# A change to a kernel

A Trainium2 kernel in raw Bass. Each change is traced through the code before it is run; then its result is given, and at the end why.

## The inputs

From the reference program:

~~~python
kernel_name = 'mk_early_fusion_d1_tok_img1024_r4_9262cf'
~~~

The reference program's inputs, by name, type and shape:

~~~text
x: float32 [32, 3, 96, 96]
txt: float32 [32, 77, 256]
L0_tok_ln1_g: float32 [768]
L0_tok_ln1_b: float32 [768]
L0_tok_W_proj: float32 [768, 256]
L0_tok_b_proj: float32 [256]
L0_tok_ln2_g: float32 [256]
L0_tok_ln2_b: float32 [256]
L0_tok_cls_token: float32 [1, 1, 256]
L0_tok_pos_emb: float32 [1, 37, 256]
L0_attn_ln_gamma: float32 [256]
L0_attn_ln_beta: float32 [256]
L0_attn_w_qkv: float32 [256, 3072]
L0_attn_w_out: float32 [1024, 256]
L0_ffn_gate_w: float32 [16, 256]
L0_ffn_gate_b: float32 [16]
L0_ffn_We1: float32 [16, 256, 128]
L0_ffn_be1: float32 [16, 128]
L0_ffn_We2: float32 [16, 128, 256]
L0_ffn_be2: float32 [16, 256]
L0_ffn_We3: float32 [16, 256, 128]
L0_ffn_be3: float32 [16, 128]
L0_ffn_ws1: float32 [256, 256]
L0_ffn_bs1: float32 [256]
L0_ffn_ws2: float32 [256, 256]
L0_ffn_bs2: float32 [256]
L0_ffn_ws3: float32 [256, 256]
L0_ffn_bs3: float32 [256]
~~~

## The kernel

This version passes the check below. Parts that the changes do not touch are left out, as marked.

~~~python
from contextlib import ExitStack
import concourse.bass as bass
from concourse import mybir
from concourse.alu_op_type import AluOpType as ALU
F32 = mybir.dt.float32
F16 = mybir.dt.float16
I32 = mybir.dt.int32
U32 = mybir.dt.uint32
ACT = mybir.ActivationFunctionType
AX = mybir.AxisListType
B, C, IMG, PATCH = 32, 3, 96, 16
SIDE = IMG // PATCH
NP = SIDE * SIDE
TXT = 77
N = NP + 1 + TXT
D = 256
KD = D // 128
HEADS, DH = 16, 64
HALF = DH // 2
QUADS = HEADS // 4
SCALE = DH ** -0.5
E, G4, EPG = 16, 4, 4
INTER = 128
SHC = 2
GB = 4
GROUPS = B // GB
GT = GB * N
HB = B // 2
PR = HB * SIDE
PCH = 2 * C
EPS = 1e-5
OC = HEADS * DH // 128
ROPES = 2
TABLES = 18
SPLIT = ((0, 0), (0, 1), (1, 0))
W_SCALE = 256.0
V_SCALE = 16.0
CHUNK = 1024
TS = 128
TOPK = 2
CAP = B * N + TS
TILES = (B * N * TOPK - E) // TS + E
ONE = D + E
IDS = ONE + 1
ROW = IDS + E
TRASH = TOPK * B * N
PLACES = 4
UNROLL = 4
BEHIND, WINDOW = 3, 6
COUNT_EXPERT, COUNT_BASE, COUNT_TILE, COUNT_TRASH, COUNT_DOWN, COUNT_FULL = 0, E, 2 * E, 2 * E + TILES, 2 * E + 2 * TILES, 3 * E + 2 * TILES
COUNTS = COUNT_FULL + -(-B * N // TS)
CHOSEN_STEP = 33
GATE_STEPS = CHOSEN_STEP + 7
PAD_STEPS = 3
TILE_STEPS = PAD_STEPS + 15
TABLE_STEPS = TILE_STEPS + 3 + 7
FAR = 1e30
class Signal:
    def __init__(self, nc, ctx, name, per_pass, start=1):
        self.name, self.per_pass, self.start, self.given = name, per_pass, start, 0
        self.sem = ctx.enter_context(nc.semaphore(name))
    def by(self, ins, count=1):
        self.given += count
        ins.then_inc(self.sem, count)
    def at(self, g, n):
        return g * self.per_pass + (n + self.start)
LATE_KEYS = [("rank",), ("cT",), ("y", "b", 0), ("y", "b", 1)]
def pe_bank_schedule():
    turns, uses = {}, [0] * 8
    def put(key, bank):
        turns[key] = (bank, uses[bank])
        uses[bank] += 1
    def values(b):
        for n in range(2):
            put(("v", b, n), 2 * b + n)
    def scores(b):
        for r in range(4):
            put(("s", b, r), r)
# ... lines 79 to 98 left out
    def hidden(key, pair):
        put((key, 1), 2 * pair)
        put((key, 3), 2 * pair + 1)
# ... lines 102 to 116 left out
    def per_bank(belongs):
        return [sum(bank == i and belongs(key) for key, (bank, _) in turns.items()) for i in range(8)]
    count = per_bank(lambda key: key[0] in ("xT", "qk") or key[0] == "v" and key[1] < 3), per_bank(lambda key: key in LATE_KEYS)
    return turns, uses, *count
def early_fusion_program(nc, a, out, zscr, hrows, xrows, yrows):
    TURN, USES, AHEAD, LATE = pe_bank_schedule()
    ctx = ExitStack()
    with ctx:
        def sb(name, shape, dt=F32):
            return ctx.enter_context(nc.sbuf_tensor(name, shape, dt))
        def sem(name):
            return ctx.enter_context(nc.semaphore(name))
        signals = []
        def signal(name, per_pass, start=1):
            signals.append(Signal(nc, ctx, name, per_pass, start))
            return signals[-1]
# ... lines 133 to 150 left out
        counts = sb("counts", [128, COUNTS])
        before = sb("before", [N, N])
        ones = sb("ones", [128, 128])
        minus_half = sb("minus_half", [128, 2 * SIDE])
        g1T = sb("g1T", [128, PCH])
# ... lines 156 to 170 left out
        few = sb("few", [128, 8, GB, G4])
        chosen = sb("chosen", [128, GB, E])
        next_row = sb("next_row", [128, E])
        number = sb("number", [128, GB + 2])
# ... lines 175 to 183 left out
        def view(space, at, p, shape):
            size = 1
            for s in shape:
                size *= s
            flat = space[0:p, at:at + size]
            names = " ".join(f"d{i}" for i in range(len(shape)))
            return flat.rearrange(f"p ({names}) -> p {names}", **{f"d{i}": s for i, s in enumerate(shape)})
        at = 0
        def place(space, p, shape):
            nonlocal at
            size = 1
            for n in shape:
                size *= n
            at += size
            return view(space, at - size, p, shape)
# ... lines 199 to 210 left out
        W_COLUMNS = at
        at = 0
        def parts(shape):
            nonlocal at
            size = 1
            for n in shape:
                size *= n
            at += size
            names = " ".join(f"d{i}" for i in range(len(shape)))
            return w_parts[:, :, at - size:at].rearrange(f"p x ({names}) -> p x {names}", **{f"d{i}": n for i, n in enumerate(shape)})
# ... lines 221 to 251 left out
        IMGF = C * PATCH * IMG
        img = [view(s, 0, PR, [C, PATCH, SIDE, PATCH]) for s in (qk_space, vp_space)]
        PF = C * PATCH * PATCH
# ... lines 255 to 263 left out
        ps = ctx.enter_context(nc.psum_tensor("ps", [128, 8, 512], F32))
# ... lines 265 to 287 left out
        for k in "af":
            parts = 1 if k == "a" else 2
            ln[k] = {n: signal(f"{k}_{n}", c, c if k == "a" else 1)
                     for n, c in (("stats", GB), ("mv", GB), ("ve", parts), ("rstd", parts), ("norm", GB))}
        a_v1, a_v2, a_v3, a_r2, a_r12 = (signal(n, 1, 1) for n in ("a_v1", "a_v2", "a_v3", "a_r2", "a_r12"))
# ... lines 293 to 310 left out
        scattered = signal("scattered", 16 * TOPK * GB, 0)
# ... lines 312 to 325 left out
        def bank_value(s, g, key, n):
            bank, turn = TURN[key]
            value = s[bank].at(g, turn + n)
            if isinstance(g, int) and g == -1:
                value += LATE[bank]
            if isinstance(g, int) and g == GROUPS - 1 and key in LATE_KEYS:
                value -= AHEAD[bank]
            return value
        def await_full(eng, g, key):
            bank = TURN[key][0]
            eng.wait_ge(full[bank].sem, bank_value(full, g, key, 1))
            return bank
        def await_taken(eng, g, key):
            bank = TURN[key][0]
            eng.wait_ge(taken[bank].sem, bank_value(taken, g, key, 1))
        def claim(g, key):
            bank = TURN[key][0]
            value = bank_value(taken, g, key, 0)
            if not (isinstance(value, int) and value == 0):
                nc.tensor.wait_ge(taken[bank].sem, value)
            return bank
        def images(g):
            return bass.ds(g * GB, GB) if not isinstance(g, int) else slice(g * GB, (g + 1) * GB)
        def passes(eng, body):
            with eng.Fori(0, GROUPS - 1) as g:
                body(g, True)
            body(GROUPS - 1, False)
        def tiles(eng, step, lag):
            for t in range(2 * UNROLL):
                step(lambda n, t=t: t - n, lambda n, t=t: (t - n) // UNROLL + 1, t % UNROLL)
            with eng.Fori(0, TILES // UNROLL - 2) as i:
                for k in range(UNROLL):
                    step(lambda n, k=k: i * UNROLL + (2 * UNROLL + k - n), lambda n, k=k: i + ((2 * UNROLL + k - n) // UNROLL + 1), k)
            for t in range(TILES, TILES + lag):
                step(lambda n, t=t: t - n, lambda n, t=t: (t - n) // UNROLL + 1, t % UNROLL)
        def pad_lists(eng, half):
            eng.wait_ge(tables_step, PAD_STEPS)
            with eng.Fori(0, E // 2) as e:
                row = eng.value_load(pad_row[0:1, bass.ds(e + half * (E // 2), 1)], min_val=0, max_val=E * CAP - TS)
                eng.dma_start(xrows[bass.ds(row, TS), :], pad_rows).then_inc(pads_out, 16)
        def experts_around(eng, at):
            t = at(0)
            window = windows[0:1, t // UNROLL:t // UNROLL + 1] if isinstance(t, int) else windows[0:1, bass.ds(t // UNROLL, 1)]
            return eng.value_load(window, min_val=0, max_val=E ** WINDOW - 1)
        def expert_at(eng, window, k, n):
            return eng.snap((window >> (4 * (k - n + BEHIND))) & (E - 1), min_val=0, max_val=E - 1)
        def live(t):
            return not isinstance(t, int) or 0 <= t < TILES
        def passed(eng, s, t):
            if not isinstance(t, int) or t >= 0:
                eng.wait_ge(s, t + 1)
        def moved_tile(eng, s, k, turn):
            if not isinstance(turn, int) or turn > 0:
                eng.wait_ge(s[k % UNROLL], turn * 16)
        block = ctx.enter_context(nc.Block())
        def load_images(eng, half):
            for i in range(HB):
                eng.dma_start(img[half][i * SIDE:(i + 1) * SIDE, :, :, :, :].rearrange("h c p w q -> h c (p w q)"),
                              a["x"][half * HB + i].rearrange("c (h p) w -> h c (p w)", p=PATCH)).then_inc(img_in[half], 16)
        @block.sync
        def _(sp):
# ... lines 387 to 401 left out
            for t, name in ((lngT, "L0_attn_ln_gamma"), (lnbT, "L0_attn_ln_beta"), (bs1T, "L0_ffn_bs1"), (bs3T, "L0_ffn_bs3")):
                sp.dma_start(t[:, :], a[name].rearrange("(c k) -> k c", k=128), allow_slow_non_contiguous=True).then_inc(tables_in, 16)
            sp.dma_start(counts[:, :], a["counts"].partition_broadcast(128)).then_inc(tables_in, 16)
            sp.dma_start(next_row[:, :], a["counts"][COUNT_BASE:COUNT_BASE + E].partition_broadcast(128)).then_inc(tables_in, 16)
            sp.dma_start(before[:, :], a["before"]).then_inc(tables_in, 16)
            sp.dma_start(number[:, :], a["number"]).then_inc(tables_in, 16)
            for c in range(KD):
                sp.dma_start(gwT[:, c, :], a["L0_ffn_gate_w"][:, c * 128:(c + 1) * 128].rearrange("e k -> k e"),
                              allow_slow_non_contiguous=True).then_inc(tables_in, 16)
            sp.dma_start(be2s[0:E, :], a["L0_ffn_be2"]).then_inc(tables_in, 16)
            sp.dma_start(be2s[E:E + 1, :], a["L0_ffn_bs2"].unsqueeze(0)).then_inc(tables_in, 16)
# ... lines 413 to 417 left out
            def store_image_tokens(half):
                sp.dma_start(zscr[half * HB:(half + 1) * HB, :, :].rearrange("b (h w) d -> (b h) w d", w=SIDE), z[half]).then_inc(z_out[half], 16)
# ... lines 420 to 422 left out
            def load_tokens(g, src):
                sp.dma_start(h[0:NP, :, :], zscr[src, :, :].rearrange("b n d -> n b d")).then_inc(h_in, 16)
                sp.dma_start(h[NP:NP + 1, :, :], a["L0_tok_cls_token"][0, :, :].unsqueeze(1).to_broadcast([1, GB, D])).then_inc(h_in, 16)
                sp.dma_start(h[NP + 1:N, :, :], a["txt"][src, :, :].rearrange("b n d -> n b d")).then_inc(h_in, 16)
            def restack(g):
                for j in range(QUADS):
                    for half in range(2):
                        sp.wait_ge(rope_sum.sem, rope_sum.at(g, 2 * (2 * j + 1) + half + 1))
                        for r in range(4):
                            to = (r % 2) * DH + half * HALF
                            restacked[j % ROPES].by(sp.dma_start(qkr[to:to + HALF, :, 2 * j + r // 2, :],
                                                                 rotated[HALF * r:HALF * (r + 1), j % ROPES, :, half, :]), 16)
# ... lines 435 to 444 left out
            def body(g, prepare):
                if prepare:
                    await_taken(sp, g, ("wo", GB - 1))
                    load_tokens(g, bass.ds((g + 1) * GB, GB))
                    restack(g)
# ... lines 450 to 454 left out
            def step(at, turn, k):
                t = at(0)
                if live(t):
                    row = sp.value_load(tile_row[0:1, t:t + 1] if isinstance(t, int) else tile_row[0:1, bass.ds(t, 1)],
                                        min_val=0, max_val=E * CAP - TS)
                    passed(sp, e_turned, at(UNROLL))
                    passed(sp, e_wid_done, at(UNROLL))
                    sp.dma_start(e_rows[:, k, :], xrows[bass.ds(row, TS), :]).then_inc(e_rows_in[k], 16)
            tiles(sp, step, 0)
            def load_results(t):
                sp.dma_start(f_y[t % PLACES][0:N, :, :, :].rearrange("n b c d -> n b (c d)"),
                             yrows[t * TOPK * GT:(t + 1) * TOPK * GT, :].rearrange("(b n c) d -> n b (c d)", b=GB, c=TOPK)).then_inc(f_in[t % PLACES], 16)
# ... lines 467 to 478 left out
        def _(pool):
# ... lines 480 to 483 left out
            nc.gpsimd.memset(minus_half[:, :], -0.5).then_inc(consts, 1)
            nc.gpsimd.memset(ones[:, :], 1.0).then_inc(consts, 1)
            pool.wait_ge(consts, 2)
            def tokenizer_power(ve_sem, rstd_sem, half, k):
                pool.wait_ge(ve_sem, half + 1)
                q = 2 * half + k
                nc.gpsimd.tensor_tensor(tok_small[:, q, 1, :], tok_small[:, q, 0, :], minus_half[0:PR, 0:SIDE],
                                        ALU.pow).then_inc(rstd_sem, 1)
            tokenizer_power(p_ve, p_rstd, 0, 0)
            tokenizer_power(p_ve, p_rstd, 1, 0)
            def split_low(i):
                pool.wait_ge(w_high, i + 1)
                cols = slice(i * CHUNK, (i + 1) * CHUNK)
                nc.gpsimd.tensor_tensor(w_parts[:, 1, cols], w13_space[:, cols], w_parts[:, 0, cols], ALU.subtract).then_inc(w_low, 1)
# ... lines 498 to 501 left out
            def power(g, k, src, dst, wait, done, images=(0, GB), part=0):
                pool.wait_ge(wait.sem, wait.at(g, part + 1))
                lo, hi = images
                done.by(nc.gpsimd.tensor_tensor(ln_small[0:N, k, dst, lo:hi], ln_small[0:N, k, src, lo:hi],
                                                minus_half[0:N, lo:hi], ALU.pow))
            def prepare_next(g):
                power(g, 0, 0, 1, ln["a"]["ve"], ln["a"]["rstd"])
                power(g, 0, 4, 5, a_v3, a_r2)
            def rotate(g, tiles_of_heads):
                for i in tiles_of_heads:
                    j, which = divmod(i, 2)
                    t, other = rotated[:, j % ROPES, which, :, :], product[:, i % 2, :, :]
                    pool.wait_ge(rope_mul.sem, rope_mul.at(g, 2 * i + 2))
                    rope_sum.by(nc.gpsimd.tensor_tensor(t[:, 0, :], t[:, 0, :], other[:, 0, :], ALU.subtract))
                    for half in range(2):
                        await_taken(pool, g, ("qk", i, half))
                    rope_sum.by(nc.gpsimd.tensor_tensor(t[:, 1, :], other[:, 1, :], t[:, 1, :], ALU.add))
# ... lines 519 to 538 left out
            def step(at, turn, k):
                t = at(3)
                if live(t):
                    passed(pool, e_y_done, t)
                    passed(pool, e_id_done, t)
                    pool.sem_inc(carrier, 1)
                    j = (k - 3) % UNROLL
                    pool.indirect_dma_start(yrows, bass.IndirectOffsetOnAxis(e_id[:, j:j + 1], 0), e_y[:, j, :], None).then_inc(e_stored[j], 16)
            tiles(pool, step, 3)
        @block.scalar
        def _(act):
# ... lines 550 to 554 left out
            for t, name in ((g1T, "L0_tok_ln1_g"), (b1T, "L0_tok_ln1_b")):
                for c in range(C):
                    act.dma_start(t[:, 2 * c:2 * c + 2], a[name].rearrange("(k q c) -> q c k", k=2, c=C)[:, c, :],
                                  allow_slow_non_contiguous=True).then_inc(tok_in, 16)
            for t, name in ((bproj, "L0_tok_b_proj"), (g2, "L0_tok_ln2_g"), (b2, "L0_tok_ln2_b")):
                act.dma_start(t, a[name].partition_broadcast(PR)).then_inc(tok_in, 16)
            act.wait_ge(tok_in, 16 * 9)
            for t in range(2 * SIDE):
# ... lines 563 to 570 left out
                if 0 <= i < W_COLUMNS // CHUNK:
                    act.wait_ge(*((wqk_in, 16 * 8) if i * CHUNK < KD * 4 * HEADS * HALF else
                                  (wv_in, 16) if i * CHUNK < KD * 4 * HEADS * HALF + KD * HEADS * DH else (wout_in, 16)))
                    cols = slice(i * CHUNK, (i + 1) * CHUNK)
                    nc.scalar.activation(w13_space[:, cols], w13_space[:, cols], ACT.Copy, scale=W_SCALE).then_inc(w_scaled, 1)
# ... lines 576 to 578 left out
            def prepare_next(g):
                for kc in range(KD):
                    bank = await_full(act, g, ("xT", kc))
                    taken[bank].by(nc.scalar.activation(xT32[:, kc, :], ps[:, bank, 0:GT], ACT.Identity,
                                                        scale=lngT[:, kc:kc + 1], bias=lnbT[:, kc:kc + 1]))
                for kc in range(KD):
                    await_taken(act, g, ("xT", kc))
                    x_high.by(nc.scalar.copy(xT[:, 0, kc, :], xT32[:, kc, :]))
                take_v(g, (0, 1, 2))
            def take_v(g, images):
                for b in images:
                    for n in range(2):
                        bank = await_full(act, g, ("v", b, n))
                        taken[bank].by(nc.scalar.activation(vv[0:N, b, n * 512:(n + 1) * 512], ps[0:N, bank, :], ACT.Copy,
                                                            scale=V_SCALE / W_SCALE))
            def body(g, prepare):
                take_v(g, (3,))
                def softmax_exp(b):
                    for r in range(4):
                        await_taken(act, g, ("s", b, r))
                        p = prob[0:N, b % 2, r, :, :]
                        s_exp.by(nc.scalar.activation(p, p, ACT.Exp, scale=SCALE))
                def take_oT(b):
                    for c in range(2):
                        bank = await_full(act, g, ("oT", b, c))
                        o_high.by(nc.scalar.copy(oT[:, 0, 4 * c:4 * c + 4, :], ps[:, bank, 0:4 * N].rearrange("p (m t) -> p m t", m=4)))
# ... lines 605 to 625 left out
                def silu(q):
                    key = f"s{q}"
                    bias = bs1T[:, q:q + 1]
                    bank = await_full(act, g, (key, 1))
                    taken[bank].by(nc.scalar.activation(sil[:, q % 2, :], ps[:, bank, 0:GT], ACT.Silu, bias=bias))
# ... lines 631 to 639 left out
                for p in range(2):
                    await_taken(act, g, ("y", "b", p))
                act.dma_start((hrows[bass.ds(g, 1), :, :, :] if prepare else hrows[g:g + 1, :, :, :]).rearrange("o n b d -> n (o b) d"),
                              h2[0:N, :, :]).then_inc(h_stored, 16)
            prepare_next(-1)
# ... lines 645 to 671 left out
        def _(dve):
            def patch_stats(half, columns):
                dve.wait_ge(img_in[half], 16 * HB)
                for w in columns:
                    for c in range(C):
                        nc.vector.bn_stats(tok_stats[:, 2 * half, w, 6 * c:6 * c + 6], img[half][:, c, :, w, :]).then_inc(p_stats, 1)
            def patch_variance(half):
                dve.wait_ge(p_stats, C * SIDE * (half + 1))
                for w in range(SIDE):
                    nc.vector.bn_aggr(tok_mv[:, 2 * half, w, :], tok_stats[:, 2 * half, w, :]).then_inc(p_mv, 1)
                dve.wait_ge(p_mv, SIDE * (half + 1))
                nc.vector.tensor_scalar(tok_small[:, 2 * half, 0, :], tok_mv[:, 2 * half, :, 1], EPS, None, ALU.add).then_inc(p_ve, 1)
            def patch_norm(t):
                half, w = divmod(t, SIDE)
                if t >= 2:
                    dve.wait_ge(p_turned, t - 1)
                nc.vector.tensor_scalar(patch[:, t % 2, :].rearrange("p (c a q) -> p c a q", c=C, a=PATCH), img[half][:, :, :, w, :],
                                        tok_mv[:, 2 * half, w, 0:1], tok_small[:, 2 * half, 1, w:w + 1],
                                        ALU.subtract, ALU.mult).then_inc(p_norm, 1)
            def token_stats(t):
                half, w = divmod(t, SIDE)
                dve.wait_ge(p_proj, t + 1)
                nc.vector.tensor_tensor(z[half][:, w, :], ps[0:PR, 4 + t % 2, 0:D], bproj, ALU.add).then_inc(z_bias, 1)
                dve.wait_ge(z_bias, t + 1)
                nc.vector.bn_stats(tok_stats[:, 2 * half + 1, w, 0:6], z[half][:, w, :]).then_inc(z_stats, 1)
            def token_variance(half):
                q = 2 * half + 1
                dve.wait_ge(z_stats, SIDE * (half + 1))
                for w in range(SIDE):
                    nc.vector.bn_aggr(tok_mv[:, q, w, :], tok_stats[:, q, w, 0:6]).then_inc(z_mv, 1)
                dve.wait_ge(z_mv, SIDE * (half + 1))
                nc.vector.tensor_scalar(tok_small[:, q, 0, :], tok_mv[:, q, :, 1], EPS, None, ALU.add).then_inc(z_ve, 1)
            def token_norm(half):
                q = 2 * half + 1
                dve.wait_ge(z_rstd, half + 1)
                for w in range(SIDE):
                    zz = z[half][:, w, :]
                    nc.vector.tensor_scalar(zz, zz, tok_mv[:, q, w, 0:1], tok_small[:, q, 1, w:w + 1], ALU.subtract, ALU.mult).then_inc(z_norm, 1)
            def token_gain(half):
                dve.wait_ge(z_norm, SIDE * (half + 1))
                zz = z[half][:, :, :]
                nc.vector.tensor_tensor(zz, zz, g2.unsqueeze(1).to_broadcast([PR, SIDE, D]), ALU.mult).then_inc(z_scaled, 1)
            def token_bias(half):
                dve.wait_ge(z_scaled, half + 1)
                zz = z[half][:, :, :]
                nc.vector.tensor_tensor(zz, zz, b2.unsqueeze(1).to_broadcast([PR, SIDE, D]), ALU.add).then_inc(z_done, 1)
# ... lines 718 to 751 left out
            def prepare_second(g):
                sm = ln_small[0:N, 0, :, :]
                dve.wait_ge(ln["a"]["rstd"].sem, ln["a"]["rstd"].at(g, 1))
                a_v1.by(nc.vector.tensor_tensor(sm[:, 2, :], ln_mv[0:N, 0, :, 1], sm[:, 1, :], ALU.mult))
                dve.wait_ge(a_v1.sem, a_v1.at(g, 1))
                a_v2.by(nc.vector.tensor_tensor(sm[:, 3, :], sm[:, 2, :], sm[:, 1, :], ALU.mult))
                dve.wait_ge(a_v2.sem, a_v2.at(g, 1))
                a_v3.by(nc.vector.tensor_scalar(sm[:, 4, :], sm[:, 3, :], EPS, None, ALU.add))
            def prepare_norm(g):
                sm = ln_small[0:N, 0, :, :]
                dve.wait_ge(a_r2.sem, a_r2.at(g, 1))
                a_r12.by(nc.vector.tensor_tensor(sm[:, 6, :], sm[:, 1, :], sm[:, 5, :], ALU.mult))
                dve.wait_ge(a_r12.sem, a_r12.at(g, 1))
                for b in range(GB):
                    ln["a"]["norm"].by(nc.vector.tensor_scalar(xn[0:N, b, :], h[0:N, b, :], ln_mv[0:N, 0, b, 0:1], sm[:, 6, b:b + 1],
                                                               ALU.subtract, ALU.mult))
            cos = cosT[:, :].unsqueeze(1).to_broadcast([128, GB, N])
            sin = sinT[:, :].unsqueeze(1).to_broadcast([128, GB, N])
            def by_image(ap):
                return ap.rearrange("p (b t) -> p b t", b=GB)
            def split_tokens(g):
                for kc in range(KD):
                    dve.wait_ge(x_high.sem, x_high.at(g, kc + 1))
                    x_low.by(nc.vector.tensor_tensor(xT[:, 1, kc, :], xT32[:, kc, :], xT[:, 0, kc, :], ALU.subtract))
            def rotate(g, tiles_of_heads):
                for i in tiles_of_heads:
# ... lines 778 to 783 left out
                    for half, (first, second) in enumerate(((cos, sin), (sin, cos))):
                        bank = await_full(dve, g, ("qk", i, half))
                        x = by_image(ps[:, bank, 0:GT])
                        t = product[:, i % 2, :, :] if half else rotated[:, j % ROPES, which, :, :]
                        rope_mul.by(nc.vector.tensor_tensor(by_image(t[:, 0, :]), x, first, ALU.mult))
                        taken[bank].by(nc.vector.tensor_tensor(by_image(t[:, 1, :]), x, second, ALU.mult))
            def body(g, prepare):
                def own(s, n):
                    dve.wait_ge(s.sem, s.at(g, n))
                def centre(b):
                    for r in range(4):
                        bank = await_full(dve, g, ("s", b, r))
                        s_max.by(nc.vector.tensor_reduce(smax[0:N, b % 2, r, :], ps[0:N, bank, 0:4 * N].rearrange("p (j t) -> p j t", j=4),
                                                         AX.X, ALU.max))
                    for r in range(4):
                        own(s_max, 4 * b + r + 1)
                        bank = TURN[("s", b, r)][0]
                        taken[bank].by(nc.vector.tensor_tensor(
                            prob[0:N, b % 2, r, :, :], ps[0:N, bank, 0:4 * N].rearrange("p (j t) -> p j t", j=4),
                            smax[0:N, b % 2, r, :].unsqueeze(2).to_broadcast([N, 4, N]), ALU.subtract))
                def token_stats(b):
                    await_taken(dve, g, ("wo", b))
                    ln["f"]["stats"].by(nc.vector.bn_stats(ln_stats[0:N, 1, b, :], h2[0:N, b, :]))
                def token_variance(part):
                    own(ln["f"]["stats"], 2 * part + 2)
                    nc.vector.memset(wait_carrier[:, :], 0.0)
                    for b in (2 * part, 2 * part + 1):
                        ln["f"]["mv"].by(nc.vector.bn_aggr(ln_mv[0:N, 1, b, :], ln_stats[0:N, 1, b, :]))
                    own(ln["f"]["mv"], 2 * part + 2)
                    both = slice(2 * part, 2 * part + 2)
                    ln["f"]["ve"].by(nc.vector.tensor_scalar(ln_small[0:N, 1, 0, both], ln_mv[0:N, 1, both, 1], EPS, None, ALU.add))
                def token_norm(part):
                    dve.wait_ge(ln["f"]["rstd"].sem, ln["f"]["rstd"].at(g, part + 1))
                    for b in (2 * part, 2 * part + 1):
                        ln["f"]["norm"].by(nc.vector.tensor_scalar(rows[0:N, b, 0:D], h2[0:N, b, :], ln_mv[0:N, 1, b, 0:1],
                                                                   ln_small[0:N, 1, 1, b:b + 1], ALU.subtract, ALU.mult))
                def split_heads(b):
                    for c in range(2):
                        dve.wait_ge(o_high.sem, o_high.at(g, 2 * b + c + 1))
                        bank = await_full(dve, g, ("oT", b, c))
                        taken[bank].by(nc.vector.tensor_tensor(oT[:, 1, 4 * c:4 * c + 4, :], ps[:, bank, 0:4 * N].rearrange("p (m t) -> p m t", m=4),
                                                               oT[:, 0, 4 * c:4 * c + 4, :], ALU.subtract))
                def add_attention(b):
                    bank = await_full(dve, g, ("wo", b))
                    taken[bank].by(nc.vector.scalar_tensor_tensor(h2[0:N, b, :], ps[0:N, bank, 0:D], 1.0 / (W_SCALE * V_SCALE),
                                                                  h[0:N, b, :], ALU.mult, ALU.add))
# ... lines 830 to 861 left out
                def gated(q):
                    key = f"s{q}"
                    bias, dst = bs3T[:, q:q + 1], shid[:, q, :]
                    await_taken(dve, g, (key, 1))
                    bank = await_full(dve, g, (key, 3))
                    taken[bank].by(nc.vector.scalar_tensor_tensor(dst, ps[:, bank, 0:GT], bias, sil[:, q % 2, :], ALU.add, ALU.mult))
                summed = []
                def add_out(e):
                    for p in range(2):
                        bank = await_full(dve, g, ("y", e, p))
                        for bb in range(2):
                            b = 2 * p + bb
                            if summed:
                                own(acc_half, 2 * (len(summed) - 1) + p + 1) if bb == 0 else await_taken(dve, g, ("y", summed[-1], p))
                            src = ps[0:N, bank, bb * D:(bb + 1) * D]
                            ins = nc.vector.tensor_tensor(h2[0:N, b, :], src, h2[0:N, b, :], ALU.add)
                            (taken[bank] if bb else acc_half).by(ins)
                    summed.append(e)
                steps = [0]
                def step(ins):
                    gate_step.by(ins)
                    steps[0] += 1
                    own(gate_step, steps[0])
                def beats(dst, tmp, x, n):
                    other = x.unsqueeze(2).to_broadcast([N, GB, n, n])
                    own_x = x.unsqueeze(3).to_broadcast([N, GB, n, n])
                    low = tri[0:N, 0:n, 0:n].unsqueeze(1).to_broadcast([N, GB, n, n])
                    step(nc.vector.tensor_tensor(dst, other, own_x, ALU.is_equal))
                    step(nc.vector.tensor_tensor(dst, dst, low, ALU.mult))
                    step(nc.vector.tensor_tensor(tmp, other, own_x, ALU.is_gt))
                    step(nc.vector.tensor_tensor(dst, dst, tmp, ALU.add))
                G = [gate[0:N, i, :, :] for i in range(8)]
                S = [few[0:N, i, :, :] for i in range(8)]
                mx, sm, rs = S[0][:, :, 0], S[0][:, :, 1], S[0][:, :, 2]
                prob_e, biased = G[2], G[3]
                def over(x, n):
                    return x.unsqueeze(2).to_broadcast([N, GB, n])
                def centre_logits():
                    bank = await_full(dve, g, ("gate",))
                    logits = ps[0:N, bank, 0:GB * E].rearrange("p (b e) -> p b e", b=GB)
                    step(nc.vector.tensor_reduce(mx, logits, AX.X, ALU.max))
                    taken[bank].by(nc.vector.tensor_tensor(G[0], logits, over(mx, E), ALU.subtract))
# ... lines 904 to 926 left out
                    def spread(x):
                        return x.unsqueeze(3).to_broadcast([N, GB, G4, EPG])
                    def grouped(x):
                        return x.rearrange("p b (g i) -> p b g i", g=G4)
                    step(nc.vector.tensor_tensor(grouped(G[4]), grouped(biased), spread(S[6]), ALU.mult))
                    step(nc.vector.tensor_tensor(grouped(G[4]), grouped(G[4]), spread(S[7]), ALU.add))
                def choose_experts():
                    first_of = counts[0:N, COUNT_DOWN:COUNT_DOWN + E].unsqueeze(1).to_broadcast([N, GB, E])
                    for n in range(TOPK):
# ... lines 936 to 940 left out
                        if n == 0:
                            step(nc.vector.scalar_tensor_tensor(G[4], G[6], -FAR, G[4], ALU.mult, ALU.add))
                    step(nc.vector.tensor_tensor(chosen[0:N, :, :], G[6], G[7], ALU.add))
                    assert steps[0] == CHOSEN_STEP, steps
                    step(nc.vector.tensor_tensor(cw[0:N, :, 0:E], chosen[0:N, :, :], prob_e, ALU.mult))
                def list_rows():
                    bank = await_full(dve, g, ("rank",))
# ... lines 948 to 994 left out
            def step(ins):
                ins.then_inc(tables_step, 1)
                steps[0] += 1
                dve.wait_ge(tables_step, steps[0])
            def table(first, n):
                return counts[:, first:first + n]
# ... lines 1001 to 1003 left out
            FULL = COUNTS - COUNT_FULL
# ... lines 1005 to 1035 left out
            for j in range(WINDOW):
                part = padded[:, j:j + (TILES // UNROLL) * UNROLL + 1:UNROLL]
                if j == 0:
                    step(nc.vector.tensor_copy(packed, part))
                else:
                    step(nc.vector.scalar_tensor_tensor(packed, part, float(E ** j), packed, ALU.mult, ALU.add))
            step(nc.vector.tensor_copy(windows[:, :], packed))
# ... lines 1043 to 1045 left out
            def step(at, turn, k):
# ... lines 1047 to 1069 left out
                if live(t3):
                    j = (k - 3) % UNROLL
                    moved_tile(dve, e_stored, j, turn(3 + UNROLL))
                    passed(dve, e_wid_done, t3)
                    trash = counts[:, COUNT_TRASH:COUNT_TRASH + TILES][:, t3:t3 + 1] if isinstance(t3, int) else \
                        counts[:, COUNT_TRASH:COUNT_TRASH + TILES][:, bass.ds(t3, 1)]
                    nc.vector.scalar_tensor_tensor(e_trash[:, j:j + 1], e_wid[:, j, 1:2], float(TRASH), trash, ALU.is_ge, ALU.mult).then_inc(e_trash_done, 1)
                    passed(dve, e_trash_done, t3)
                    nc.vector.tensor_tensor(e_id[:, j:j + 1], e_wid[:, j, 1:2], e_trash[:, j:j + 1], ALU.add).then_inc(e_id_done, 1)
                    passed(dve, e_y_full, t3)
                    nc.vector.tensor_scalar(e_y[:, j, :], ps[:, 6 + j % 2, 0:D], e_wid[:, j, 0:1], None, ALU.mult).then_inc(e_y_done, 1)
            tiles(dve, step, 3)
            dve.wait_ge(f_sums_in, 16 * GROUPS)
            for t in range(GROUPS):
                k = t % PLACES
                dve.wait_ge(f_in[k], 16 * (t // PLACES + 1))
                sums = f_h[t][0:N, :, :]
                nc.vector.tensor_tensor(sums, sums, f_y[k][0:N, :, 0, :], ALU.add).then_inc(f_half, 1)
                dve.wait_ge(f_half, t + 1)
                nc.vector.tensor_tensor(sums, sums, f_y[k][0:N, :, 1, :], ALU.add).then_inc(f_sum, 1)
        @block.tensor
        def _(pe):
            pe.wait_ge(ident_in, 16)
            def turn(t):
                pe.wait_ge(p_norm, t + 1)
                if t >= 2:
                    pe.wait_ge(p_affine, PCH * (t - 1))
                for m in range(PCH):
                    last = nc.tensor.transpose(ps[:, 2 * (t % 2) + m // 3, (m % 3) * PR:(m % 3 + 1) * PR],
                                               patch[:, t % 2, m * 128:(m + 1) * 128], ident[0:PR, 0:PR])
                last.then_inc(p_turned, 1)
            def project(t):
                pe.wait_ge(p_affine, PCH * (t + 1))
                if t >= 2:
                    pe.wait_ge(z_bias, t - 1)
                for m in range(PCH):
                    last = nc.tensor.matmul(ps[0:PR, 4 + t % 2, 0:D], patchT[:, t % 2, m, :], wp[:, m, :],
                                            start=(m == 0), stop=(m == PCH - 1))
                last.then_inc(p_proj, 1)
            turn(0)
            pe.wait_ge(wp_in, 16 * 2)
            for t in range(2 * SIDE):
                if t + 1 < 2 * SIDE:
                    turn(t + 1)
                project(t)
            def turn_tokens(g, key, x, s, images=range(GB)):
                pe.wait_ge(s.sem, s.at(g, images[-1] + 1))
                for kc in range(KD):
                    bank = TURN[(key, kc)][0] if images[0] else claim(g, (key, kc))
                    for b in images:
                        last = nc.tensor.transpose(ps[:, bank, b * N:(b + 1) * N], x[0:N, b, kc * 128:(kc + 1) * 128], ident[0:N, 0:N])
                    if images[-1] == GB - 1:
                        full[bank].by(last)
                    else:
                        f_turned.by(last)
            def over_features(bank, w, x):
                for kc in range(KD):
                    last = nc.tensor.matmul(ps[:, bank, 0:GT], w(kc), x[:, kc, :], start=(kc == 0), stop=(kc == KD - 1))
                full[bank].by(last)
            def project_qk(g):
                for kc in range(KD):
                    await_taken(pe, g, ("xT", kc))
                pe.wait_ge(x_low.sem, x_low.at(g, KD))
                for i in range(2 * QUADS):
                    j, which = divmod(i, 2)
                    for half in range(2):
                        bank = claim(g, ("qk", i, half))
                        for kc in range(KD):
                            for wp, xp in SPLIT:
                                last = nc.tensor.matmul(ps[:, bank, 0:GT], wqk[:, wp, kc, which, half, j * 128:(j + 1) * 128], xT[:, xp, kc, :],
                                                        start=(kc == 0 and (wp, xp) == SPLIT[0]), stop=(kc == KD - 1 and (wp, xp) == SPLIT[-1]))
                        full[bank].by(last)
            def project_v(g, images):
                for b in images:
                    for n in range(2):
                        bank = claim(g, ("v", b, n))
                        for kc in range(KD):
                            for wp, xp in SPLIT:
                                last = nc.tensor.matmul(ps[0:N, bank, :], xT[:, xp, kc, b * N:(b + 1) * N], wv[:, wp, kc, n * 512:(n + 1) * 512],
                                                        start=(kc == 0 and (wp, xp) == SPLIT[0]), stop=(kc == KD - 1 and (wp, xp) == SPLIT[-1]))
                        full[bank].by(last)
            turn_tokens(-1, "xT", xn, ln["a"]["norm"])
            pe.wait_ge(w_low, W_COLUMNS // CHUNK)
            project_qk(-1)
            project_v(-1, (0, 1, 2))
            def body(g, prepare):
                def scores(b):
                    cols = slice(b * N, (b + 1) * N)
                    for r in range(4):
                        claim(g, ("s", b, r))
                    for j in range(QUADS):
                        for r in range(4):
                            rows = slice(DH * (r % 2), DH * (r % 2 + 1))
                            last = nc.tensor.matmul(ps[0:N, r, j * N:(j + 1) * N], qkr[rows, 0, 2 * j + r // 2, cols],
                                                    qkr[rows, 1, 2 * j + r // 2, cols], start=True, stop=True)
                            if j == QUADS - 1:
                                full[r].by(last)
                def turn_probs(b):
                    for r in range(4):
                        pe.wait_ge(s_exp.sem, s_exp.at(g, 4 * b + r + 1))
                        bank = claim(g, ("pT", b, r))
                        for j in range(QUADS):
                            last = nc.tensor.transpose(ps[0:N, bank, j * N:(j + 1) * N], prob[0:N, b % 2, r, j, :], ident[0:N, 0:N])
                        full[bank].by(last)
                def attend(b):
                    for r in range(4):
                        await_taken(pe, g, ("pT", b, r))
                    for c in range(2):
                        bank = claim(g, ("o", b, c))
                        for i in range(8):
                            head = 8 * c + i
                            j, r = divmod(head, 4)
                            last = nc.tensor.matmul(ps[0:N, bank, i * DH:(i + 1) * DH], probT[0:N, r, j * N:(j + 1) * N],
                                                    vv[0:N, b, head * DH:(head + 1) * DH], start=True, stop=True)
                        full[bank].by(last)
                def turn_heads(b):
                    for c in range(2):
                        await_taken(pe, g, ("o", b, c))
                    for c in range(2):
                        bank = claim(g, ("oT", b, c))
                        for m in range(4):
                            chunk = 4 * c + m
                            last = nc.tensor.transpose(ps[:, bank, m * N:(m + 1) * N], o[0:N, chunk * 128:(chunk + 1) * 128], ident[0:N, 0:N])
                        full[bank].by(last)
                def project_heads(b):
                    for c in range(2):
                        await_taken(pe, g, ("oT", b, c))
                    bank = claim(g, ("wo", b))
                    for c in range(OC):
                        for wp, xp in SPLIT:
                            last = nc.tensor.matmul(ps[0:N, bank, 0:D], oT[:, xp, c, :], wout[:, wp, c, :],
                                                    start=(c == 0 and (wp, xp) == SPLIT[0]), stop=(c == OC - 1 and (wp, xp) == SPLIT[-1]))
                    full[bank].by(last)
                for moved in restacked:
                    pe.wait_ge(moved.sem, moved.at(g, 0))
                scores(0)
                project_v(g, (3,))
                for b in range(GB):
                    if b == 0:
                        for bb in range(GB):
                            for n in range(2):
                                await_taken(pe, g if bb == 3 else g - 1, ("v", bb, n))
                    if b + 1 < GB:
                        scores(b + 1)
                    turn_probs(b)
                    if b:
                        turn_heads(b - 1)
                    attend(b)
                    if b:
                        project_heads(b - 1)
                def hidden(q, part):
                    cols = slice(part * GT // 2, (part + 1) * GT // 2)
                    for n, ws in ((1, ws1), (3, ws3)):
                        key = (f"s{q}", n)
                        bank = TURN[key][0] if part else claim(g, key)
                        for kc in range(KD):
                            last = nc.tensor.matmul(ps[:, bank, cols], ws[:, kc, q * 128:(q + 1) * 128], fT[:, kc, cols],
                                                    start=(kc == 0), stop=(kc == KD - 1))
                        if part:
                            full[bank].by(last)
                turn_heads(GB - 1)
                turn_tokens(g, "fT", rows, ln["f"]["norm"], (0, 1))
                project_heads(GB - 1)
                pe.wait_ge(shared_in, 16 * 3)
                pe.wait_ge(f_early.sem, f_early.at(g, KD))
                for q in range(SHC):
                    hidden(q, 0)
                turn_tokens(g, "fT", rows, ln["f"]["norm"], (2, 3))
                for kc in range(KD):
                    await_taken(pe, g, ("fT", kc))
                bank = claim(g, ("gate",))
                for b in range(GB):
                    for kc in range(KD):
                        last = nc.tensor.matmul(ps[0:N, bank, b * E:(b + 1) * E], fT[:, kc, b * N:(b + 1) * N], gwT[:, kc, :],
                                                start=(kc == 0), stop=(kc == KD - 1))
                full[bank].by(last)
                def out_rows(key, lhs, rhs):
                    for p in range(2):
                        bank = claim(g, ("y", key, p))
                        for bb in range(2):
                            b = 2 * p + bb
                            for c in range(len(lhs)):
                                last = nc.tensor.matmul(ps[0:N, bank, bb * D:(bb + 1) * D], lhs[c][:, b * N:(b + 1) * N], rhs[c],
                                                        start=(c == 0), stop=(c == len(lhs) - 1))
                        full[bank].by(last)
                for q in range(SHC):
                    hidden(q, 1)
                for q in range(SHC):
                    await_taken(pe, g, (f"s{q}", 3))
                if prepare:
                    turn_tokens(g, "xT", xn, ln["a"]["norm"])
                out_rows("s", [shid[:, c, :] for c in range(SHC)], [ws2[:, c, :] for c in range(SHC)])
                if prepare:
                    project_qk(g)
                    project_v(g, (0, 1, 2))
                pe.wait_ge(gate_step.sem, gate_step.at(g, CHOSEN_STEP + 1))
                bank = claim(g, ("cT",))
                for b in range(GB):
                    last = nc.tensor.transpose(ps[0:E + 1, bank, b * N:(b + 1) * N], cw[0:N, b, :], ident[0:N, 0:N])
                full[bank].by(last)
                bank = claim(g, ("rank",))
                for b in range(GB):
                    for bb in range(b + 1):
                        nc.tensor.matmul(ps[0:N, bank, b * E:(b + 1) * E], before[:, :] if bb == b else ones[0:N, 0:N],
                                         chosen[0:N, bb, :], start=(bb == 0), stop=(bb == b))
                for b in range(GB):
                    last = nc.tensor.matmul(ps[:, bank, GB * E:(GB + 1) * E], ones[0:N, :], chosen[0:N, b, :],
                                            start=(b == 0), stop=(b == GB - 1))
                full[bank].by(last)
                await_taken(pe, g, ("cT",))
                out_rows("b", [cT], [be2s[:, :]])
            passes(pe, body)
            for key in [("rank",), ("cT",), ("y", "b", 0), ("y", "b", 1), ("s0", 1), ("s0", 3), ("s1", 1), ("s1", 3)]:
                await_taken(pe, GROUPS - 1, key)
            pe.wait_ge(tables_step, TILE_STEPS)
            for i in range(2):
                last = nc.tensor.transpose(ps[0:1, 0, i * 128:(i + 1) * 128], t_tile[:, i:i + 1], ident[:, :])
            last.then_inc(tables_turned, 1)
            pe.wait_ge(experts_in, 16 * 5)
            pe.wait_ge(tables_step, TABLE_STEPS)
            window = [None]
            def step(at, turn, k):
                t0, t1, t2, t3 = (at(n) for n in range(4))
                if k == 0:
                    window[0] = experts_around(pe, at)
                if live(t1):
                    e1 = expert_at(pe, window[0], k, 1)
                if live(t3):
                    e3 = expert_at(pe, window[0], k, 3)
                if live(t0):
                    moved_tile(pe, e_rows_in, k, turn(0))
                    passed(pe, e_xT_done, at(2))
                    for kc in range(KD):
                        last = nc.tensor.transpose(ps[:, k % 2, kc * TS:(kc + 1) * TS], e_rows[:, k, kc * 128:(kc + 1) * 128], ident[:, :])
                    last.then_inc(e_turned, 1)
                if live(t1):
                    j = (k - 1) % 2
                    passed(pe, e_xT_done, t1)
                    passed(pe, e_biased, at(3))
                    for kc in range(KD):
                        last = nc.tensor.matmul(ps[:, 2 + j, 0:2 * INTER], e_xT[:, j, kc, :],
                                                w13[:, bass.ds(e1, 1), kc, :].rearrange("p o n -> p (o n)"),
                                                start=(kc == 0), stop=(kc == KD - 1))
                    last.then_inc(e_h_done, 1)
                if live(t2):
                    j = (k - 2) % 2
                    passed(pe, e_hid_done, t2)
                    passed(pe, e_hidT_done, at(4))
                    nc.tensor.transpose(ps[:, 4 + j, 0:TS], e_hid[:, j, :], ident[:, :]).then_inc(e_hid_turned, 1)
                if live(t3):
                    j = (k - 3) % 2
                    passed(pe, e_hidT_done, t3)
                    passed(pe, e_y_done, at(5))
                    nc.tensor.matmul(ps[:, 6 + j, 0:D], e_hidT[:, j, :], we2[:, bass.ds(e3, 1), :].rearrange("p o n -> p (o n)"),
                                     start=True, stop=True).then_inc(e_y_full, 1)
            tiles(pe, step, 3)
        for s in signals:
            assert s.given == 2 * s.per_pass, (s.name, s.given, s.per_pass)
INPUTS = ["x", "txt", "L0_tok_ln1_g", "L0_tok_ln1_b", "L0_tok_W_proj", "L0_tok_b_proj", "L0_tok_ln2_g", "L0_tok_ln2_b",
          "L0_tok_cls_token", "L0_tok_pos_emb", "L0_attn_ln_gamma", "L0_attn_ln_beta", "L0_attn_w_qkv", "L0_attn_w_out",
          "L0_ffn_gate_w", "L0_ffn_gate_b", "L0_ffn_We1", "L0_ffn_be1", "L0_ffn_We2", "L0_ffn_be2", "L0_ffn_We3",
          "L0_ffn_be3", "L0_ffn_ws1", "L0_ffn_bs1", "L0_ffn_ws2", "L0_ffn_bs2", "L0_ffn_ws3", "L0_ffn_bs3"]
def shape_constants():
    import numpy as np
    inv = (1.0 / 10000.0 ** (np.arange(0, DH, 2, dtype=np.float32) / np.float32(DH))).astype(np.float32)
    rows = np.arange(N)
    step = np.where(rows < NP, rows, np.where(rows == NP, 0, rows - 1)).astype(np.float32)
    angle = (inv[:, None] * step[None, :]).astype(np.float32)
    return {"cosT": np.tile(np.cos(angle), (4, 1)).astype(np.float32) / np.float32(W_SCALE),
            "sinT": np.tile(np.sin(angle), (4, 1)).astype(np.float32) / np.float32(W_SCALE),
            "ident": np.eye(128, dtype=np.float32),
            "counts": np.concatenate([np.arange(E), np.arange(E) * CAP + 1, np.arange(TILES), np.arange(TILES) * TS,
                                      E - np.arange(E),
                                      np.arange(COUNTS - COUNT_FULL) * TS]).astype(np.float32),
            "before": np.triu(np.ones((N, N), np.float32), 1),
            "number": np.concatenate([(TOPK * (np.arange(GB)[None, :] * N + np.arange(128)[:, None])),
                                      TRASH + np.arange(128)[:, None], np.arange(128)[:, None]], axis=1).astype(np.float32),
            "tri": (np.arange(E)[None, :] < np.arange(E)[:, None]).astype(np.float32).reshape(-1)}
def kernel(**inputs):
    import numpy as np
    import concourse.bacc as bacc
    from concourse.bass_utils import run_bass_kernel_spmd
    nc = bacc.Bacc("TRN2", target_bir_lowering=False, num_devices=1)
    arrays, aps = {}, {}
    for name, array in [(n, inputs[n]) for n in INPUTS] + list(shape_constants().items()):
        array = np.ascontiguousarray(array)
        arrays[f"in_{name}"] = array
        aps[name] = nc.dram_tensor(f"in_{name}", array.shape, F32, kind="ExternalInput").ap()
    zscr = nc.dram_tensor("image_tokens", (B, NP, D), F32, kind="Internal").ap()
    out = nc.dram_tensor("out_0", (B, N, D), F32, kind="ExternalOutput").ap()
    hrows = nc.dram_tensor("sums_without_experts", (GROUPS, N, GB, D), F32, kind="Internal").ap()
    xrows = nc.dram_tensor("expert_lists", (E * CAP, ROW), F32, kind="Internal").ap()
    yrows = nc.dram_tensor("expert_results", (TRASH + TILES * TS, D), F32, kind="Internal").ap()
    early_fusion_program(nc, aps, out, zscr, hrows, xrows, yrows)
    result = run_bass_kernel_spmd(nc, [arrays], core_ids=[0])
    return result.results[0]["out_0"]
~~~

## The check

Each version is built for the chip and then run in the instruction-level simulator with its race detector on. The run must end, and the outputs must be finite and agree with the reference within bounds. A version can fail by a data race, a semaphore race, a deadlock, NaN or inf, wrong values, a read of memory that it has not written, or a refusal by the build. The simulator fills memory that was never written with NaN and refuses most reads of bytes that still belong to an earlier tile.

## Change 1, to the kernel above

~~~diff
--- before.py
+++ after.py
@@ -1268,13 +1268,12 @@
                     last = nc.tensor.transpose(ps[0:E + 1, bank, b * N:(b + 1) * N], cw[0:N, b, :], ident[0:N, 0:N])
                 full[bank].by(last)
                 bank = claim(g, ("rank",))
-                for b in range(GB):
-                    for bb in range(b + 1):
-                        nc.tensor.matmul(ps[0:N, bank, b * E:(b + 1) * E], before[:, :] if bb == b else ones[0:N, 0:N],
-                                         chosen[0:N, bb, :], start=(bb == 0), stop=(bb == b))
-                for b in range(GB):
-                    last = nc.tensor.matmul(ps[:, bank, GB * E:(GB + 1) * E], ones[0:N, :], chosen[0:N, b, :],
-                                            start=(b == 0), stop=(b == GB - 1))
+                for n in range(1, GB + 1):
+                    nc.tensor.matmul(ps[:, bank, n * E:(GB + 1) * E], ones[0:N, :], chosen[0:N, 0:GB + 1 - n, :].rearrange("p b e -> p (b e)"),
+                                     start=(n == 1), stop=(n == GB))
+                nc.tensor.matmul(ps[0:N, bank, 0:E], before[:, :], chosen[0:N, 0, :], start=True, stop=True)
+                last = nc.tensor.matmul(ps[0:N, bank, E:GB * E], before[:, :], chosen[0:N, 1:GB, :].rearrange("p b e -> p (b e)"),
+                                        start=False, stop=True, skip_group_check=True)
                 full[bank].by(last)
                 await_taken(pe, g, ("cT",))
                 out_rows("b", [cT], [be2s[:, :]])
~~~

### Trace

1. One hunk, in the tensor queue's `("rank",)` section of `body`.
 a. The two `for b` nests (10 matmuls, then 4) are removed.
 b. Added: a loop `n` = 1..4 writing `ps[:, bank, n*E:(GB+1)*E]` with stationary `ones[0:N, :]` and moving `chosen[0:N, 0:GB+1-n, :]`, `start=(n == 1)`, `stop=(n == GB)`.
 c. Added: `ps[0:N, bank, 0:E]` from `before` and `chosen[0:N, 0, :]`, `start=True, stop=True`.
 d. Added: `ps[0:N, bank, E:GB*E]` from `before` and `chosen[0:N, 1:GB, :]`, `start=False, stop=True, skip_group_check=True`.
 e. `full[bank].by(last)` is kept, on the new last matmul. No wait is removed.

2. Shapes. E = 16, GB = 4, N = 36 + 1 + 77 = 114.
 n=1: columns 16:80 (64); `chosen[0:N, 0:4, :]` gives 4·16 = 64.
 n=2: columns 32:80 (48); three images, 48.
 n=3: columns 48:80 (32); two images, 32.
 n=4: columns 64:80 (16); one image, 16.
 Item d: columns 16:64 (48); three images, 48. `chosen` is [128, GB, E], so b and e merge contiguously. K = 114 on both operands; M is 128 for `ones[0:N, :]` and 114 for `before`. Everything lies in one bank of 512 fp32. Operands are SBUF and output PSUM, which are legal for TensorE.

3. Intended sums. Old block b (columns 16b:16b+16) was before·chosen[b] plus ones·chosen[bb] for bb < b; block 4 was the total over 128 partitions. In the new loop block m receives chosen[m-n] for n = 1..min(m,4): block 1 gets image 0, block 2 gets images 1 and 0, block 3 gets 2, 1, 0, and block 4 gets 3, 2, 1, 0. The prefix sums and the total are right if every accumulation takes effect. Items c and d should then add the `before` terms.

4. Synchronization. `pe.wait_ge(gate_step.sem, gate_step.at(g, CHOSEN_STEP + 1))` still precedes all reads of `chosen`, and the step that writes it, `step(nc.vector.tensor_tensor(chosen[0:N, :, :], G[6], G[7], ALU.add))`, is asserted as step 33, which that wait covers. `claim(g, ("rank",))` still precedes the first write. The Trainium skill says matmuls start and complete in program order, so one increment on the last matmul covers all six. `full[bank]` is incremented once, as before, so `s.given == 2 * s.per_pass` is unaffected. No race or deadlock arises at this site.

5. Do the flags do what step 3 needs? Bits by hand:
 n=1, `start=True`: bits of the bank are cleared on all four quadrants; columns 16:80 are overwritten and their bits set.
 n=2..4, `start=False`: the bits on 32:80, 48:80 and 64:80 are set, so each adds. After n=4 blocks 1..4 hold the right prefixes.
 Item c, `start=True`, writes columns 0:16 on partitions 0:114. The Trainium skill's PSUM page states that such a matmul clears the bits, not the data, over the whole 2 KiB bank containing the output times the quadrants written, whichever columns it writes. 114 partitions touch ⌈114/32⌉ = 4 quadrants. So the bits on columns 16:80 become clear, with their data kept; only 0:16 are set again.
 Item d, `start=False`, columns 16:64: bits are clear, so it overwrites. Blocks 1..3 become before·chosen[b] alone; the prefixes of earlier images are lost. Block 4 (64:80) is untouched and keeps the correct total.

6. Could anything restore those bits? Between c and d no matmul is printed, and DVE or ACT writes do not change bits. `skip_group_check=True` concerns a check on groups, not the bits. In the removed code each block's group was finished before the next `start=True`, so clearing bits harmed nothing there. The loss happens in every group, on every schedule.

7. Consequence. `bank = await_full(dve, g, ("rank",))` is in `list_rows`, whose remaining body is left out, so exactly how rank becomes an address is not visible. The printed parts give the purpose: `next_row` is loaded from `COUNT_BASE`, `xrows` is "expert_lists" of E·CAP rows, and `scattered` counts TOPK·GB DMAs per group. For an expert chosen by tokens of several images, the rank restarts at 0 in images 1, 2 and 3, so tokens of different images get the same list row. The total in block 4 still counts them all, so if the lists advance by it, rows are left that nobody writes.

8. What do those holes hold? `xrows` is an Internal DRAM tensor. The printed writer besides the scatter is `pad_lists`, which writes TS rows from one `pad_row` per expert. With about 4·114·2/16 = 57 choices per expert and group, spread over four images, around three quarters of the positions would collide. Holes inside a list stay unwritten and read as NaN by `sp.dma_start(e_rows[:, k, :], xrows[bass.ds(row, TS), :])`, which feeds transposes, matmuls and the row ids used by the store.

9. Second path, independent of the holes: a token whose row was overwritten loses its entry, so its place in `yrows` is never stored. Second path's read: `load_results` loads each group's rows of `yrows`, that unwritten NaN among them, for `nc.vector.tensor_tensor(sums, sums, f_y[k][0:N, :, 0, :], ALU.add)` to add to the sums of the output.

10. Weighing. Item c's bank-wide clear before item d's accumulate is certain on every schedule and corrupts the ranks of images 1..3. Finite wrong numbers alone would need every row to be written, which steps 8 and 9 contradict. Two scatters hitting one row, or a garbage row id, are possible rivals, but they rest on unseen lines. The forecast is failure by NaN from rows that were never filled, with plain wrong values as the nearest alternative.

Verdict before the run: it produces NaN or inf (chance of passing: 4 in 100).

### Result

The version failed with a data race.

~~~text
RaceCondition: Single-core race (core 0)
WRITE(expert_lists) without proper synchronization with prior op WRITE(expert_lists) that updates scattered to 16, but this WRITE only waited on scattered >= 0. Both are SDMA packets (numbered per (queue, engine) ring, over the whole run, in the order their producers registered them): prior is packet #0 on SWDGE queue 0 (qPoolDynamic) engine 0; current is packet #1 on SWDGE queue 0 (qPoolDynamic) engine 6: different SDMA engines of one queue, and nothing but a waited semaphore orders packets across engines. Remedy: wait the earlier DMA's semaphore before issuing the later one, or keep every pa [cut]
Prior Instruction I-737 :  PL DMACopy out=[dt.float32@expert_lists_set:[[289, 60416], [1, 289]]] in=[dt.float32@vp_space_set+5920:[[7744, 114], [1, 289]], dt.uint32@row_of_set:[[8, 114], [1, 1]], R[Pool_last_index_735]] queue=qPoolDynamic mode=Copy oob_is_err=True cce_op=AluOpType.bypass single_packet=False ant_dge_precooked=False  update:S[scattered]+=16
Current Instruction I-740 :  PL DMACopy out=[dt.float32@expert_lists_set:[[289, 60416], [1, 289]]] in=[dt.float32@vp_space_set+6209:[[7744, 114], [1, 289]], dt.uint32@row_of_set+1:[[8, 114], [1, 1]], R[Pool_last_index_738]] queue=qPoolDynamic mode=Copy oob_is_err=True cce_op=AluOpType.bypass single_packet=False ant_dge_precooked=False  update:S[scattered]+=16
~~~

## Trying a fix

Step 5 found it: item c's `start=True` clears the bits of columns 16:80, so item d overwrites the prefixes. Images 0 and 1 (`row_of` columns 0 and 1, I-737 and I-740) then repeat rows of `expert_lists`, written on engines 0 and 6 with only `scattered >= 0` waited.

~~~diff
--- before.py
+++ after.py
@@ -1272,5 +1272,5 @@
                     nc.tensor.matmul(ps[:, bank, n * E:(GB + 1) * E], ones[0:N, :], chosen[0:N, 0:GB + 1 - n, :].rearrange("p b e -> p (b e)"),
                                      start=(n == 1), stop=(n == GB))
-                nc.tensor.matmul(ps[0:N, bank, 0:E], before[:, :], chosen[0:N, 0, :], start=True, stop=True)
+                nc.tensor.matmul(ps[0:N, bank, 0:E], before[:, :], chosen[0:N, 0, :], start=False, stop=True, skip_group_check=True)
                 last = nc.tensor.matmul(ps[0:N, bank, E:GB * E], before[:, :], chosen[0:N, 1:GB, :].rearrange("p b e -> p (b e)"),
                                         start=False, stop=True, skip_group_check=True)
~~~

The n=1 matmul writes 128 partitions and clears the whole bank, setting bits only on columns 16:80. Item c therefore still overwrites 0:16, while item d now adds to the kept prefixes, so list rows are distinct again. No wait or count changes. The flag on item c matches the one on item d; the values still rest on the bits. The remaining risk is the group bookkeeping around the last `stop`. Chance of passing: 90 in 100.

The patched version passed the check.

The run confirms the patch: with item c's `start=True` gone the check passes, group bookkeeping included; it was not run on a chip. It cures the fault, since item d again adds to the prefixes. No wait is added and no merged matmul given up. That I-737 and I-740 carry images 0 and 1 rests on left-out scatter lines, though sources one `ROW` apart make it likely. No other printed place shows the slip.

## Why change 1 failed

The Trainium skill's PSUM page decides it: opening a group clears written bits over the bank in every quadrant touched, and a later matmul without that flag overwrites where the bits are still clear. The removed code was safe because each block's sum was complete before the next `start=True`. The scatters needed no order while their rows were distinct. A chip would be harmed: the clearing is measured on trn2, and list entries would be overwritten. Not run there.

The trace in hindsight. Steps 2, 3, 5 and 6 hold: shapes, intended prefixes, the four quadrants and the lost adds all recount correctly. Step 7 reaches equal list rows for tokens of different images.

Step 10 went wrong. It set aside "Two scatters hitting one row" as only a possible rival resting on unseen lines, ranked NaN first, and did not weigh whether anything orders the scatters of a group. `scattered = signal("scattered", 16 * TOPK * GB, 0)` counts 128 increments per group, 16 for each of eight DMAs. That count alone does not show whether a wait stands between them, and the lines that issue them are left out. The message settles it: the later scatter waited only for `scattered >= 0`, and nothing but a waited semaphore orders packets across engines. The colliding writes also come before `sp.dma_start(e_rows[:, k, :], xrows[bass.ds(row, TS), :])`, so the race detector meets them before any hole is read.

The NaN of steps 8 and 9 was never observed, since the check stopped earlier. The patched version lacks its source: the ranks are complete.

To carry over. When matmuls that share a PSUM bank and a 32-partition quadrant are reordered or merged, check that no `start=True` there falls between a partial sum and its later `start=False` add. If the damaged values index scatters, look for colliding unordered writes before looking for unwritten holes.
